# A change to a kernel

A Trainium2 kernel in raw Bass. Each change is traced through the code before it is run; then its result is given, and at the end why.

## The inputs

From the reference program:

~~~python
kernel_name = 'mk_gnn_preln_d1_gnn_r32_46c8c8'
_drawn_inputs = setup_inputs
def setup_inputs(seed: int=0):
    np.random.seed(seed)
    _w = jnp.asarray
    def _rec_inputs():
        import jax
        import jax.numpy as jnp
        _gk = jax.random.key(seed)
        x = -0.000202 + 1 * jax.random.normal(jax.random.fold_in(_gk, 1), (3125, 128), jnp.float32)
        _s = jax.random.randint(jax.random.fold_in(_gk, 2), (25000,), 0, 3125, jnp.int32)
        _d = jax.random.randint(jax.random.fold_in(_gk, 3), (25000,), 0, 3125, jnp.int32)
        _loop = jnp.arange(3125, dtype=jnp.int32)
        src = jnp.concatenate([_s, _d, _loop])
        dst = jnp.concatenate([_d, _s, _loop])
        _o = jnp.argsort(dst, stable=True)
        src = src[_o]
        dst = dst[_o]
        edge_type_32 = jax.random.randint(jax.random.fold_in(_gk, 12), (53125,), 0, 32, jnp.int32)
        edge_weight = jax.random.uniform(jax.random.fold_in(_gk, 13), (53125,), jnp.float32, 0.0, 1)
        return (x, src, dst, edge_type_32, edge_weight)
    x, src, dst, edge_type_32, edge_weight = _rec_inputs()
    def _L0_gnn_setup():
        import jax, jax.numpy as jnp
        import numpy as np
        import math
        N_NODES = 50000
        N_EDGES = 50000
        IN_CH = 128
        OUT_CH = 128
        N_REL = 32
        key = jax.random.key(seed)
        k1, k2, k3, k4, k5, k6 = jax.random.split(key, 6)
        x = jax.random.normal(k1, (N_NODES, IN_CH), dtype=jnp.float32)
        edge_index = jax.random.randint(k2, (2, N_EDGES), 0, N_NODES, dtype=jnp.int64)
        edge_type = jax.random.randint(k3, (N_EDGES,), 0, N_REL, dtype=jnp.int64)
        edge_norm = jax.random.uniform(k4, (N_EDGES,), dtype=jnp.float32)
        stdv = 1.0 / math.sqrt(IN_CH)
        weight_relation = jax.random.uniform(k5, (N_REL, IN_CH, OUT_CH), dtype=jnp.float32, minval=-stdv, maxval=stdv)
        root = jax.random.uniform(k6, (IN_CH, OUT_CH), dtype=jnp.float32, minval=-stdv, maxval=stdv)
        return {'x': x, 'weight_relation': weight_relation, 'root': root, 'edge_index': edge_index, 'edge_type': edge_type, 'edge_norm': edge_norm, 'dim': N_NODES}
    _L0_gnn_all = _L0_gnn_setup()
    _L0_gnn_in = {k: v for k, v in _L0_gnn_all.items() if k in ('weight_relation', 'root')}
    del _L0_gnn_all
    return {'x': x, 'src': src, 'dst': dst, 'edge_type_32': edge_type_32, 'edge_weight': edge_weight, 'L0_gnn_weight_relation': _L0_gnn_in['weight_relation'], 'L0_gnn_root': _L0_gnn_in['root']}
def setup_inputs(seed=0):
    import zlib
    import numpy as np
    out = dict(_drawn_inputs(seed))
    spreads = {}
    factors = {}
    for name, (base, spread) in spreads.items():
        noise = np.random.default_rng([zlib.crc32(name.encode()), seed]).standard_normal(out[name].shape)
        drawn = base * np.exp(spread * noise) if base else spread * noise
        out[name] = jnp.asarray(drawn.astype(out[name].dtype))
    for name, factor in factors.items():
        out[name] = (out[name] * factor).astype(out[name].dtype)
    return out
~~~

## The kernel

This version passes the check below.

~~~python
import math
import numpy as np
import concourse.bass as bass
from concourse import mybir
F32 = mybir.dt.float32
F32R = mybir.dt.float32r
I32 = mybir.dt.int32
U32 = mybir.dt.uint32
ALU = mybir.AluOpType
ACT = mybir.ActivationFunctionType
AX = mybir.AxisListType
P = 128
NODES, FEAT, RELS, EDGES = 3125, 128, 32, 53125
EPS = 1e-5
GROUPS = -(-NODES // P)
FULL_GROUPS, TAIL_NODES = NODES // P, NODES % P
COLS = -(-EDGES // P)
SLOTS = 512
IN_ROWS = COLS * P // SLOTS
FULL_IN_ROWS, TAIL_EDGES = EDGES // SLOTS, EDGES % SLOTS
FOUR, PART = 4, P // 4
BLK = IN_ROWS
assert IN_ROWS * SLOTS == COLS * P and IN_ROWS - FULL_IN_ROWS == 1
ROW_BITS = 17
SEG_ONE = 4096
assert NODES * RELS < 2 ** ROW_BITS and NODES < SEG_ONE
KEY_BASE = 0x40000000
SECOND_KEY = float(2 ** 65)
PAD_KEY = 1.7014118e38
SEG_TYPES = 12
FIRST_ROWS = NODES * SEG_TYPES
STEPS = ((0, 8), (8, 4), (12, 8), (20, 8), (28, 4))
STEP_TYPES = 8
BANK = 512
BANK_TYPES = BANK // FEAT
assert sum(n for _, n in STEPS) == RELS and all(n % BANK_TYPES == 0 for _, n in STEPS)
STAGE = 4
HBANK, HBANKS = 4, 4
BATCH = 4
BODY = 8
RING = 104
X_PARTS = 3
LAPS = COLS // RING
COPY_LAG, TURN_LAG, OUT_LAG = 2, 3, 5
SPARE = (7, 6)
LAP_BODIES = RING // BODY
assert COLS == LAPS * RING and RING % BODY == 0 and BODY == 2 * BATCH
MRING, SRING = 8, 4
assert BODY % MRING == 0
ACT_EVERY, ACT_AHEAD = 5, 3
FLAG_AT = 52
COPY_AHEAD = 2
SHARE = 3
MISS = 1e-6
def windows():
    n = COLS // FOUR
    k = np.arange(n + 1)
    ways = np.array([math.lgamma(n + 1) - math.lgamma(i + 1) - math.lgamma(n - i + 1) for i in k])
    shares = np.arange(1, 4096) / 4096
    at_most = []
    for q in shares:
        chances = np.ones(1)
        for rank in range(FOUR):
            p = sum(math.comb(FOUR, i) * q ** i * (1 - q) ** (FOUR - i) for i in range(rank + 1, FOUR + 1))
            chances = np.convolve(chances, np.exp(ways + k * math.log(p) + (n - k) * math.log(max(1 - p, 1e-300))))
        at_most.append(np.cumsum(chances))
    at_most = np.array(at_most)
    top = [float(shares[np.argmax(at_most[:, c] <= MISS)]) if at_most[-1, c] <= MISS else 1.0
           for c in range(COLS)]
    seam = SEG_TYPES / RELS
    def node(q):
        return NODES * (q / seam if q < seam else (1 - q) / (1 - seam))
    found = []
    for c in range(COLS):
        low, high = 1 - top[COLS - 1 - c], top[c]
        at = [node(low), node(high)] + ([float(NODES)] if low < seam < high else [])
        found.append((max(0, int(min(at))) // 2 * 2, min(NODES + 1, int(max(at)) // 2 * 2 + 2)))
    return found
def build(nc, x, src, dst, edge_type, edge_weight, w_rel, root, limits, out):
    table_rows = nc.dram_tensor("table", (NODES * RELS, FEAT), F32, kind="Internal").ap()
    first_rows = table_rows[0:FIRST_ROWS, :]
    first_table = first_rows.rearrange("(n r) f -> n (r f)", r=SEG_TYPES)
    second_table = table_rows[FIRST_ROWS:, :].rearrange("(n r) f -> n (r f)", r=RELS - SEG_TYPES)
    window = windows()
    units = [(t0, n, g) for t0, n in STEPS for g in range(GROUPS)]
    UNITS = len(units)
    FIRST_UNITS = GROUPS * sum(t0 < SEG_TYPES for t0, _ in STEPS)
    prods = [0]
    for _, n, _ in units:
        prods.append(prods[-1] + n // BANK_TYPES)
    WIDE = max(b - a for a, b in window)
    banks = [(b * BANK, min(GROUPS * P, (b + 1) * BANK)) for b in range(-(-GROUPS * P // BANK))]
    last_col = [max(c for c, (a, e) in enumerate(window) if a < hi and e > lo) for lo, hi in banks]
    done = sorted(range(len(banks)), key=lambda b: (last_col[b], -b))
    early_col = {u: i for i, u in enumerate(range(FLAG_AT + SHARE - 1, UNITS, SHARE))}
    EARLY = len(early_col)
    early_banks = [b for b in range(len(banks)) if b < HBANK]
    assert all(hi <= early_banks[-1] * BANK + BANK for _, hi in window[:EARLY])
    act_cols = list(range(EARLY + ACT_AHEAD, COLS, ACT_EVERY))
    dve_cols = [c for c in range(COLS) if c not in act_cols]
    from contextlib import ExitStack
    ctx = ExitStack()
    with ctx:
        def sb(name, shape, dt=F32):
            return ctx.enter_context(nc.sbuf_tensor(name, shape, dt))
        def sem(name):
            return ctx.enter_context(nc.semaphore(name))
        x_sb = sb("x_sb", [P, GROUPS, FEAT])
        iota = sb("iota", [P, GROUPS * P])
        ident = sb("ident", [P, P])
        w_hi = sb("w_hi", [P, RELS * FEAT], F32R)
        w_lo = sb("w_lo", [P, RELS * FEAT], F32R)
        root_hi = sb("root_hi", [P, FEAT], F32R)
        root_lo = sb("root_lo", [P, FEAT], F32R)
        hT_hi = sb("hT_hi", [P, GROUPS * P], F32R)
        hT_lo = sb("hT_lo", [P, GROUPS * P], F32R)
        stage = sb("stage", [P, STAGE, STEP_TYPES * FEAT])
        key = sb("key", [P, 2, SLOTS])
        wgt = sb("wgt", [P, SLOTS])
        swap = sb("swap", [P, 2, SLOTS // 2], I32)
        kept = sb("kept", [P, SLOTS // 2])
        row_idx = sb("row_idx", [P, COLS], U32)
        ring_idx = sb("ring_idx", [P, RING], U32)
        src_abs = sb("src_abs", [P, COLS])
        seg_s = sb("seg_s", [P, COLS])
        place = sb("place", [P, COLS])
        turned = sb("turned", [P, COLS])
        tmp_i = sb("tmp_i", [P, COLS], I32)
        limit = sb("limit", [P, 2, COLS])
        late = sb("late", [P, 2])
        late_i = sb("late_i", [1, 1], I32)
        outside = sb("outside", [P, 1])
        long_f = sb("long_f", [1, 1])
        long_i = sb("long_i", [1, 1], I32)
        stats = sb("stats", [P, GROUPS, 6])
        mean_var = sb("mean_var", [P, GROUPS, 2])
        dev = sb("dev", [P, GROUPS])
        rstd = sb("rstd", [P, GROUPS])
        shift = sb("shift", [P, GROUPS])
        m_hi = sb("m_hi", [P, MRING, FEAT], F32R)
        m_lo = sb("m_lo", [P, MRING, FEAT], F32R)
        sel = sb("sel", [P, SRING, WIDE], F32R)
        act_sel = w_hi[:, 0:2 * WIDE].rearrange("p (s c) -> p s c", c=WIDE)
        dist = stage[:, 2:4, :].rearrange("p s c -> p (s c)")
        one = sb("one", [P, 1])
        ring = sb("ring", [P, RING * FEAT])
        rows = ring[:, :].rearrange("p (s f) -> p s f", f=FEAT)
        w_raw = ring[:, 0:RELS * FEAT]
        h_raw = ring[:, 4096:4096 + GROUPS * P].rearrange("p (g f) -> p g f", f=FEAT)
        hT_raw = ring[:, 7296:7296 + GROUPS * P]
        e_all = ring[:, 10496:10496 + 5 * SLOTS]
        e_w = e_all[0:IN_ROWS, 0:SLOTS]
        e_stage = stage[0:IN_ROWS, :, :].rearrange("p s c -> p (s c)").bitcast(I32)
        e_int = e_stage[:, 0:3 * SLOTS].rearrange("p (a c) -> p a c", c=SLOTS)
        e_seg, e_turn, e_place = (e_all[0:IN_ROWS, (1 + i) * SLOTS:(2 + i) * SLOTS] for i in range(3))
        e_hi = e_stage[:, 3 * SLOTS:4 * SLOTS]
        e_low = e_stage[:, 4 * SLOTS:5 * SLOTS]
        four_key = e_stage[:, 5 * SLOTS:8 * SLOTS].bitcast(F32)
        half_w, four_w = e_all[0:IN_ROWS, SLOTS:2 * SLOTS], e_all[0:IN_ROWS, 2 * SLOTS:4 * SLOTS]
        root_raw = e_all[:, 4 * SLOTS:4 * SLOTS + FEAT]
        psum = ctx.enter_context(nc.psum_tensor("psum", [P, 8, 512], F32))
        acc = psum[:, :, :].rearrange("p b c -> p (b c)")
        const_ready = sem("const_ready")
        pads_ready = sem("pads_ready")
        edges_in = sem("edges_in")
        weights_in = sem("weights_in")
        x_in = [sem(f"x_in{k}") for k in range(X_PARTS)]
        limit_in = sem("limit_in")
        w_in = [sem(f"w_in{q}") for q in range(len(STEPS))]
        root_in = sem("root_in")
        key_step = sem("key_step")
        four_step = sem("four_step")
        edges_t = sem("edges_t")
        sort_in = sem("sort_in")
        sort_step = sem("sort_step")
        ln_step = sem("ln_step")
        dev_ready = sem("dev_ready")
        h_ready = sem("h_ready")
        h_t = sem("h_t")
        hT_copied = sem("hT_copied")
        hT_hi_ready = sem("hT_hi_ready")
        hT_lo_ready = sem("hT_lo_ready")
        w_hi_ready = sem("w_hi_ready")
        w_lo_ready = sem("w_lo_ready")
        root_ready = sem("root_ready")
        prod_ready = sem("prod_ready")
        prod_copied = sem("prod_copied")
        stored = [sem(f"stored{s}") for s in range(STAGE)]
        late_ready = sem("late_ready")
        decode = sem("decode")
        turn = sem("turn")
        late_seen = sem("late_seen")
        stat_step = sem("stat_step")
        check = sem("check")
        sel_ready = sem("sel_ready")
        dist_ready = sem("dist_ready")
        act_sel_ready = sem("act_sel_ready")
        pass_summed = sem("pass_summed")
        outside_t = sem("outside_t")
        long_ready = sem("long_ready")
        sums_copied = sem("sums_copied")
        sums_turned = sem("sums_turned")
        idx_ready = sem("idx_ready")
        gathered = [sem(f"gathered{k}") for k in range(2)]
        batch_begun = sem("batch_begun")
        hi_ready = sem("hi_ready")
        col_ready = sem("col_ready")
        col_summed = sem("col_summed")
        out_ready = sem("out_ready")
        out_stored = sem("out_stored")
        CHECKED = 4
        NSTEP = int(math.log2(SLOTS)) * (int(math.log2(SLOTS)) + 1) // 2
        SORT_OPS, FOUR_OPS = 6, 7
        block = ctx.enter_context(nc.Block())
        @block.sync
        def _(sp):
            sp.wait_ge(pads_ready, 3)
            for i, a in enumerate((src, dst, edge_type)):
                sp.dma_start(e_int[0:FULL_IN_ROWS, i, :],
                             a[0:FULL_IN_ROWS * SLOTS].rearrange("(p c) -> p c", c=SLOTS)).then_inc(edges_in, 16)
            per = FULL_GROUPS // X_PARTS
            sp.wait_ge(pads_ready, 4)
            for k in range(X_PARTS):
                sp.dma_start(x_sb[:, k * per:(k + 1) * per, :],
                             x[k * per * P:(k + 1) * per * P, :].rearrange("(g p) f -> p g f", p=P)).then_inc(x_in[k], 16)
            sp.dma_start(x_sb[0:TAIL_NODES, FULL_GROUPS, :], x[FULL_GROUPS * P:NODES, :]).then_inc(x_in[-1], 16)
            for q, (t0, n) in enumerate(STEPS):
                sp.dma_start(w_raw[:, t0 * FEAT:(t0 + n) * FEAT].rearrange("d (r o) -> d r o", o=FEAT),
                             w_rel[t0:t0 + n].rearrange("r d o -> d r o")).then_inc(w_in[q], 16)
            for u, (t0, n, g) in enumerate(units):
                nodes = slice(g * P, min((g + 1) * P, NODES))
                table, t0 = (first_table, t0) if t0 < SEG_TYPES else (second_table, t0 - SEG_TYPES)
                sp.wait_ge(prod_copied, prods[u + 1])
                sp.dma_start(table[nodes, t0 * FEAT:(t0 + n) * FEAT],
                             stage[0:nodes.stop - nodes.start, u % STAGE, 0:n * FEAT]).then_inc(stored[u % STAGE], 16)
            for k, b in enumerate(done):
                g = b * BANK // P
                sp.wait_ge(out_ready, k + 1)
                if g < FULL_GROUPS:
                    sp.dma_start(out[g * P:(g + 4) * P, :].rearrange("(g p) f -> p g f", p=P),
                                 x_sb[:, g:g + 4, :]).then_inc(out_stored, 16)
                else:
                    sp.dma_start(out[g * P:NODES, :], x_sb[0:TAIL_NODES, g, :]).then_inc(out_stored, 16)
            for s in range(STAGE):
                sp.wait_ge(stored[s], 16 * len(range(s, UNITS, STAGE)))
            sp.wait_ge(out_stored, 16 * len(banks))
        @block.gpsimd
        def _(pool):
            nc.gpsimd.memset(ident[:], 0.0).then_inc(const_ready, 1)
            pool.wait_ge(const_ready, 1)
            nc.gpsimd.affine_select(out=ident[:], in_=ident[:], compare_op=ALU.not_equal, fill=1.0, base=0,
                                    pattern=[[-1, P]], channel_multiplier=1).then_inc(const_ready, 1)
            nc.gpsimd.memset(key[:, :, COLS:SLOTS], PAD_KEY).then_inc(const_ready, 1)
            nc.gpsimd.memset(wgt[:, COLS:SLOTS], 0.0).then_inc(const_ready, 1)
            nc.gpsimd.iota(iota[:], pattern=[[1, GROUPS * P]], base=0, channel_multiplier=0,
                           allow_small_or_imprecise_dtypes=True).then_inc(const_ready, 1)
            nc.gpsimd.memset(one[:], 1.0).then_inc(const_ready, 1)
            def w_low(q):
                c = slice(STEPS[q][0] * FEAT, sum(STEPS[q]) * FEAT)
                pool.wait_ge(w_hi_ready, q + 1)
                nc.gpsimd.tensor_tensor(w_lo[:, c], w_raw[:, c], w_hi[:, c], ALU.subtract).then_inc(w_lo_ready, 1)
            w_low(0)
            pool.wait_ge(ln_step, 3)
            for g in range(GROUPS):
                nc.gpsimd.tensor_scalar(h_raw[:, g, :], x_sb[:, g, :], rstd[:, g:g + 1], shift[:, g:g + 1],
                                        ALU.mult, ALU.add).then_inc(h_ready, 1)
            for c in range(-(-GROUPS // 4)):
                pool.wait_ge(hT_hi_ready, c + 1)
                s = slice(c * 512, min(GROUPS * P, (c + 1) * 512))
                nc.gpsimd.tensor_tensor(hT_lo[:, s], hT_raw[:, s], hT_hi[:, s], ALU.subtract).then_inc(hT_lo_ready, 1)
            for q in range(1, len(STEPS)):
                w_low(q)
            pool.wait_ge(root_ready, 1)
            nc.gpsimd.tensor_tensor(root_lo[:], root_raw, root_hi[:], ALU.subtract).then_inc(root_ready, 1)
            pool.wait_ge(late_ready, 1)
            nc.gpsimd.partition_all_reduce(late[:, 1:2], late[:, 0:1], P, bass.bass_isa.ReduceOp.max).then_inc(late_seen, 1)
            pool.wait_ge(late_seen, 1)
            nc.gpsimd.tensor_copy(late_i[:], late[0:1, 1:2]).then_inc(late_seen, 1)
            pool.wait_ge(late_seen, 2)
            is_late = pool.value_load(late_i[0:1, 0:1], min_val=0, max_val=1)
            def table_stored(units):
                for s in range(STAGE):
                    pool.wait_ge(stored[s], 16 * len(range(s, units, STAGE)))
            table_stored(FIRST_UNITS)
            pool.wait_ge(idx_ready, 1)
            pool.wait_ge(w_lo_ready, len(STEPS))
            pool.wait_ge(root_ready, 2)
            pool.wait_ge(h_t, -(-GROUPS // 4))
            pool.wait_ge(hT_lo_ready, -(-GROUPS // 4))
            def gather(b0, from_rows=table_rows):
                for s in range(b0 * BATCH, (b0 + 1) * BATCH):
                    nc.gpsimd.indirect_dma_start(
                        out=rows[:, s, :], out_offset=None, in_=from_rows,
                        in_offset=bass.IndirectOffsetOnAxis(ap=ring_idx[:, s:s + 1], axis=0),
                    ).then_inc(gathered[b0 % 2], 16)
            PER_LAP = RING // BATCH
            def first_lap(b, from_rows):
                if b >= 2:
                    pool.wait_ge(gathered[b % 2], 16 * BATCH * (b // 2))
                gather(b, from_rows)
            with pool.If(is_late > 0):
                table_stored(UNITS)
                for b in range(PER_LAP):
                    first_lap(b, table_rows)
            with pool.Else():
                for b in range(PER_LAP):
                    first_lap(b, first_rows)
            table_stored(UNITS)
            with pool.Fori(1, LAPS) as lap:
                for b in range(PER_LAP):
                    if b % 2 == 0:
                        pool.wait_ge(idx_ready, (lap - 1) * (RING // BODY) + b // 2 + 2)
                    pool.wait_ge(gathered[b % 2], lap * (16 * BATCH * PER_LAP // 2) + 16 * BATCH * (b // 2))
                    pool.sem_inc(batch_begun, 1)
                    gather(b)
        @block.scalar
        def _(act):
            act.wait_ge(pads_ready, 3)
            for i, a in enumerate((src, dst, edge_type)):
                act.dma_start(e_int[FULL_IN_ROWS:IN_ROWS, i, 0:TAIL_EDGES],
                              a[FULL_IN_ROWS * SLOTS:EDGES].rearrange("(p c) -> p c", p=1)).then_inc(edges_in, 16)
            act.dma_start(e_w[0:FULL_IN_ROWS, :],
                          edge_weight[0:FULL_IN_ROWS * SLOTS].rearrange("(p c) -> p c", c=SLOTS)).then_inc(weights_in, 16)
            act.dma_start(e_w[FULL_IN_ROWS:IN_ROWS, 0:TAIL_EDGES],
                          edge_weight[FULL_IN_ROWS * SLOTS:EDGES].rearrange("(p c) -> p c", p=1)).then_inc(weights_in, 16)
            act.dma_start(root_raw, root).then_inc(root_in, 16)
            act.dma_start(limit[:], limits.partition_broadcast(P)).then_inc(limit_in, 16)
            def w_high(q):
                c = slice(STEPS[q][0] * FEAT, sum(STEPS[q]) * FEAT)
                act.wait_ge(w_in[q], 16)
                nc.scalar.activation(w_hi[:, c], w_raw[:, c], ACT.Copy).then_inc(w_hi_ready, 1)
            w_high(0)
            act.wait_ge(ln_step, 1)
            nc.scalar.activation(dev[:], rstd[:], ACT.Sqrt).then_inc(dev_ready, 1)
            for c in range(-(-GROUPS // 4)):
                s = slice(c * 512, min(GROUPS * P, (c + 1) * 512))
                n = s.stop - s.start
                act.wait_ge(h_t, c + 1)
                nc.scalar.activation(hT_raw[:, s], psum[:, c % 4, 0:n], ACT.Relu).then_inc(hT_copied, 1)
                nc.scalar.activation(hT_hi[:, s], psum[:, c % 4, 0:n], ACT.Relu).then_inc(hT_hi_ready, 1)
            act.wait_ge(edges_t, 2)
            def copy_unit(u):
                n = units[u][1]
                if u % 4 == 3 and u // 4 + 1 < len(STEPS):
                    w_high(u // 4 + 1)
                if u == 4 * len(STEPS) - 1:
                    act.wait_ge(root_in, 16)
                    nc.scalar.activation(root_hi[:], root_raw, ACT.Copy).then_inc(root_ready, 1)
                if u >= STAGE:
                    act.wait_ge(stored[u % STAGE], 16 * (u // STAGE))
                for k in range(n // BANK_TYPES):
                    act.wait_ge(prod_ready, prods[u] + k + 1)
                    nc.scalar.activation(stage[:, u % STAGE, k * BANK:(k + 1) * BANK],
                                         psum[:, HBANK + (prods[u] + k) % HBANKS, :], ACT.Copy).then_inc(prod_copied, 1)
            for u in range(FLAG_AT):
                copy_unit(u)
            def high(t, slot, u, first):
                if u % BATCH == 0:
                    act.wait_ge(gathered[u // BATCH], t * (16 // 2) + (16 * BATCH))
                if not (first and u < MRING):
                    act.wait_ge(col_summed, t + (u - MRING + 1))
                nc.scalar.activation(m_hi[:, u % MRING, :], ring[:, bass.ds((slot + u) * FEAT, FEAT)],
                                     ACT.Copy, scale=wgt[:, bass.ds(t + u, 1)]).then_inc(hi_ready, 1)
            def act_select(n):
                c = act_cols[n]
                lo, hi = window[c]
                if n >= 2:
                    act.wait_ge(col_summed, act_cols[n - 2] + 1)
                if n:
                    act.wait_ge(act_sel_ready, n)
                nc.scalar.activation(dist[:, 0:hi - lo], iota[:, lo:hi], ACT.Square, scale=-1.0,
                                     bias=src_abs[:, c:c + 1]).then_inc(dist_ready, 1)
                act.wait_ge(dist_ready, n + 1)
                nc.scalar.activation(act_sel[:, n % 2, 0:hi - lo], dist[:, 0:hi - lo], ACT.Relu, scale=-1.0,
                                     bias=one[:]).then_inc(act_sel_ready, 1)
            act.wait_ge(const_ready, 6)
            act.wait_ge(decode, 7)
            act.wait_ge(long_ready, 1)
            is_long = act.value_load(long_i[0:1, 0:1], min_val=0, max_val=1)
            with act.If(is_long > 0):
                for u in range(FLAG_AT, UNITS):
                    copy_unit(u)
                for u in range(BODY):
                    high(0, 0, u, True)
                for lap in range(LAPS):
                    with act.Fori(max(1, lap * LAP_BODIES), (lap + 1) * LAP_BODIES) as body:
                        for u in range(BODY):
                            high(body * BODY, (body - lap * LAP_BODIES) * BODY, u, False)
            with act.Else():
                def weigh(c):
                    t = c // BODY * BODY
                    high(t, t % RING, c % BODY, c < BODY)
                for u in range(FLAG_AT, UNITS):
                    copy_unit(u)
                    if u + COPY_AHEAD in early_col:
                        weigh(early_col[u + COPY_AHEAD])
                for k in (2, 3):
                    act.wait_ge(stored[k], 16 * len(range(k, UNITS, STAGE)))
                for c in range(EARLY, COLS):
                    weigh(c)
                    if c + ACT_AHEAD in act_cols:
                        act_select(act_cols.index(c + ACT_AHEAD))
        @block.tensor
        def _(pe):
            pe.wait_ge(const_ready, 2)
            def to_partitions(bank, edges):
                for b in range(COLS // BLK):
                    last = nc.tensor.transpose(psum[:, bank, b * BLK:(b + 1) * BLK],
                                               edges[:, b * P:(b + 1) * P], ident[0:IN_ROWS, 0:IN_ROWS])
                last.then_inc(edges_t, 1)
            pe.wait_ge(four_step, 3 * FOUR_OPS - 2)
            to_partitions(6, four_key)
            pe.wait_ge(four_step, 3 * FOUR_OPS)
            to_partitions(7, four_w)
            for c in range(-(-GROUPS // 4)):
                if c >= 4:
                    pe.wait_ge(hT_hi_ready, c - 3)
                for g in range(4 * c, min(GROUPS, 4 * c + 4)):
                    pe.wait_ge(h_ready, g + 1)
                    last = nc.tensor.transpose(psum[:, c % 4, (g % 4) * P:(g % 4 + 1) * P], h_raw[:, g, :], ident[:])
                last.then_inc(h_t, 1)
            pe.wait_ge(sort_in, 2)
            def make_unit(u):
                t0, types, g = units[u]
                pe.wait_ge(w_lo_ready, u // GROUPS + 1)
                pe.wait_ge(hT_lo_ready, g // 4 + 1)
                nodes = slice(g * P, (g + 1) * P)
                for k in range(types // BANK_TYPES):
                    n = prods[u] + k
                    if n >= HBANKS:
                        pe.wait_ge(prod_copied, n - HBANKS + 1)
                    cols = slice(t0 * FEAT + k * BANK, t0 * FEAT + (k + 1) * BANK)
                    bank = psum[:, HBANK + n % HBANKS, :]
                    nc.tensor.matmul(bank, hT_hi[:, nodes], w_hi[:, cols], start=True, stop=False)
                    nc.tensor.matmul(bank, hT_hi[:, nodes], w_lo[:, cols], start=False, stop=False)
                    nc.tensor.matmul(bank, hT_lo[:, nodes], w_hi[:, cols], start=False, stop=True).then_inc(prod_ready, 1)
            for u in range(FLAG_AT):
                make_unit(u)
            pe.wait_ge(check, CHECKED)
            nc.tensor.matmul(psum[0:1, 3, 0:P], outside[:], ident[:], start=True, stop=True).then_inc(outside_t, 1)
            pe.wait_ge(root_ready, 2)
            pe.wait_ge(long_ready, 1)
            def start_sums(some):
                for lo, hi in (banks[b] for b in some):
                    for k, (r, h) in enumerate(((root_hi, hT_hi), (root_lo, hT_hi), (root_hi, hT_lo))):
                        nc.tensor.matmul(acc[:, lo:hi], r[:], h[:, lo:hi], start=(k == 0), stop=False,
                                         skip_group_check=True)
            start_sums(early_banks)
            def start_late_sums():
                pe.wait_ge(prod_copied, prods[UNITS])
                start_sums([b for b in range(len(banks)) if b not in early_banks])
            def add(lo, hi, chosen, c):
                for part in (m_hi, m_lo):
                    for b_lo, b_hi in banks:
                        a, e = max(lo, b_lo), min(hi, b_hi)
                        if a < e:
                            last = nc.tensor.matmul(acc[:, a:e], part[:, c % MRING, :],
                                                    chosen[:, a - lo:e - lo],
                                                    start=False, stop=False, skip_group_check=True)
                return last
            def turn_bank(k):
                lo, hi = banks[done[k]]
                pe.wait_ge(sums_copied, k + 1)
                if k >= 2:
                    pe.wait_ge(out_ready, k - 1)
                for a in range(0, hi - lo, P):
                    last = nc.tensor.transpose(psum[:, SPARE[k % 2], a:a + P], stage[:, k % 2, a:a + P], ident[:])
                last.then_inc(sums_turned, 1)
            is_long = pe.value_load(long_i[0:1, 0:1], min_val=0, max_val=1)
            with pe.If(is_long > 0):
                for u in range(FLAG_AT, UNITS):
                    make_unit(u)
                start_late_sums()
                with pe.Fori(0, COLS // BODY) as body:
                    for u in range(BODY):
                        for p, (lo, hi) in enumerate(banks):
                            n = u * len(banks) + p
                            pe.wait_ge(sel_ready, body * (BODY * len(banks)) + (n + 1))
                            add(lo, hi, sel[:, n % SRING, :], u).then_inc(pass_summed, 1)
                        pe.sem_inc(col_summed, 1)
                for k in range(len(banks)):
                    turn_bank(k)
            with pe.Else():
                def sum_column(c):
                    if c in act_cols:
                        n = act_cols.index(c)
                        pe.wait_ge(act_sel_ready, n + 1)
                        chosen = act_sel[:, n % 2, :]
                    else:
                        chosen = sel[:, dve_cols.index(c) % SRING, :]
                    pe.wait_ge(col_ready, c + 1)
                    add(*window[c], chosen, c).then_inc(col_summed, 1)
                for u in range(FLAG_AT, UNITS):
                    make_unit(u)
                    if u in early_col:
                        sum_column(early_col[u])
                start_late_sums()
                k = 0
                for c in range(EARLY, COLS):
                    sum_column(c)
                    while k < len(banks) and last_col[done[k]] + TURN_LAG <= c:
                        turn_bank(k)
                        k += 1
                for k in range(k, len(banks)):
                    turn_bank(k)
        @block.vector
        def _(dve):
            nc.vector.memset(e_int[96:IN_ROWS, 0:2, TAIL_EDGES:SLOTS], 0).then_inc(pads_ready, 1)
            nc.vector.memset(e_int[96:IN_ROWS, 2, TAIL_EDGES:SLOTS], RELS - 1).then_inc(pads_ready, 1)
            nc.vector.memset(e_w[96:IN_ROWS, TAIL_EDGES:SLOTS], 0.0).then_inc(pads_ready, 1)
            nc.vector.memset(x_sb[:, FULL_GROUPS, :], 0.0).then_inc(pads_ready, 1)
            dve.wait_ge(edges_in, 16 * 6)
            e_src, e_dst, e_typ = (e_int[:, i, :] for i in range(3))
            nc.vector.tensor_scalar(e_seg, e_typ, float(SEG_TYPES), None, ALU.is_ge).then_inc(key_step, 1)
            nc.vector.tensor_scalar(e_turn, e_src, -2.0, float(NODES - 1), ALU.mult, ALU.add).then_inc(key_step, 1)
            nc.vector.scalar_tensor_tensor(e_low[:], e_dst, float(SEG_TYPES), e_typ, ALU.mult, ALU.add).then_inc(key_step, 1)
            nc.vector.tensor_scalar(e_place, e_dst, float(RELS - 2 * SEG_TYPES), float(FIRST_ROWS - SEG_TYPES),
                                    ALU.mult, ALU.add).then_inc(key_step, 1)
            dve.wait_ge(key_step, 4)
            nc.vector.tensor_tensor(e_place, e_place, e_seg, ALU.mult).then_inc(key_step, 1)
            dve.wait_ge(key_step, 5)
            nc.vector.tensor_tensor(e_low[:], e_low[:], e_place, ALU.add).then_inc(key_step, 1)
            nc.vector.scalar_tensor_tensor(e_turn, e_turn, float(SEG_ONE), e_seg, ALU.add, ALU.mult).then_inc(key_step, 1)
            dve.wait_ge(key_step, 7)
            nc.vector.tensor_tensor(e_hi[:], e_src, e_turn, ALU.add).then_inc(key_step, 1)
            dve.wait_ge(key_step, 8)
            nc.vector.tensor_scalar(e_hi[:], e_hi[:], ROW_BITS, KEY_BASE, ALU.logical_shift_left,
                                    ALU.bitwise_or).then_inc(key_step, 1)
            dve.wait_ge(key_step, 9)
            nc.vector.tensor_tensor(e_hi[:], e_hi[:], e_low[:], ALU.bitwise_or).then_inc(key_step, 1)
            dve.wait_ge(key_step, 10)
            dve.wait_ge(weights_in, 32)
            in_key, in_w = e_hi.bitcast(F32), e_w
            def outer_inner(v, c):
                v = v[:, 0:SLOTS].rearrange("p (i u c) -> p i u c", u=4, c=c)
                return v[:, :, 0:4:3, :], v[:, :, 1:3, :]
            def in_two(v, c):
                v = v[:, 0:SLOTS].rearrange("p (i j h c) -> p i j h c", i=2, h=2, c=c)
                return v[:, :, :, 0, :], v[:, :, :, 1, :]
            def exchanged(v):
                lower = v[:, 0:18 * PART].rearrange("p (i u c) -> p i u c", u=9, c=PART)
                upper = v[:, PART:15 * PART].rearrange("p (i u c) -> p i u c", u=7, c=PART)
                return lower[:, :, 0:7:2, :], upper[:, :, 0:7:2, :]
            steps = (
                (outer_inner(in_key, PART), outer_inner(four_key, PART), outer_inner(in_w, PART), outer_inner(half_w, PART)),
                (in_two(four_key, 2 * PART), outer_inner(in_key, 2 * PART), in_two(half_w, 2 * PART), outer_inner(in_w, 2 * PART)),
                (in_two(in_key, PART), exchanged(four_key), in_two(in_w, PART), exchanged(four_w)))
            for i, ((ka, kb), (na, nb), (wa, wb), (va, vb)) in enumerate(steps):
                did = FOUR_OPS * i
                sw = swap[0:IN_ROWS, i % 2, :].rearrange("p (i u c) -> p i u c", i=ka.shape[1], c=ka.shape[3])
                if i:
                    dve.wait_ge(four_step, did)
                nc.vector.tensor_tensor(sw, ka, kb, ALU.is_gt).then_inc(four_step, 1)
                nc.vector.tensor_copy(va, wa).then_inc(four_step, 1)
                nc.vector.tensor_copy(vb, wb).then_inc(four_step, 1)
                nc.vector.tensor_tensor(na, ka, kb, ALU.min).then_inc(four_step, 1)
                nc.vector.tensor_tensor(nb, ka, kb, ALU.max).then_inc(four_step, 1)
                dve.wait_ge(four_step, did + 2)
                nc.vector.copy_predicated(va, sw, wb).then_inc(four_step, 1)
                dve.wait_ge(four_step, did + 3)
                nc.vector.copy_predicated(vb, sw, wa).then_inc(four_step, 1)
            for g in range(GROUPS):
                k = min(g * X_PARTS // FULL_GROUPS, X_PARTS - 1)
                dve.wait_ge(x_in[k], 32 if k == X_PARTS - 1 else 16)
                nc.vector.bn_stats(stats[:, g, :], x_sb[:, g, :]).then_inc(stat_step, 1)
            for g in range(GROUPS):
                dve.wait_ge(stat_step, g + 1)
                last = nc.vector.bn_aggr(mean_var[:, g, :], stats[:, g, :])
            last.then_inc(stat_step, 1)
            dve.wait_ge(stat_step, GROUPS + 1)
            nc.vector.tensor_scalar(rstd[:], mean_var[:, :, 1], EPS, None, ALU.add).then_inc(ln_step, 1)
            dve.wait_ge(const_ready, 4)
            dve.wait_ge(edges_t, 1)
            nc.vector.tensor_copy(key[:, 0, 0:COLS], psum[:, 6, 0:COLS]).then_inc(sort_in, 1)
            dve.wait_ge(edges_t, 2)
            nc.vector.tensor_copy(wgt[:, 0:COLS], psum[:, 7, 0:COLS]).then_inc(sort_in, 1)
            dve.wait_ge(dev_ready, 1)
            nc.vector.reciprocal(rstd[:], dev[:]).then_inc(ln_step, 1)
            dve.wait_ge(ln_step, 2)
            nc.vector.scalar_tensor_tensor(shift[:], mean_var[:, :, 0], -1.0, rstd[:], ALU.mult,
                                           ALU.mult).then_inc(ln_step, 1)
            dve.wait_ge(sort_in, 2)
            step = 0
            for m in range(1, int(math.log2(SLOTS)) + 1):
                for d in range(m - 1, -1, -1):
                    h = 2 ** d
                    mirror = d == m - 1
                    now, new = key[:, step % 2, :], key[:, (step + 1) % 2, :]
                    width = COLS if COLS % (2 * h) == 0 else SLOTS
                    def halves(v):
                        v = v[:, 0:width].rearrange("p (b c) -> p b c", c=2 * h)
                        return v[:, :, 0:h], (v[:, :, 2 * h - 1:h - 1:-1] if mirror else v[:, :, h:2 * h])
                    (ka, kb), (na, nb), (wa, wb) = halves(now), halves(new), halves(wgt[:, :])
                    sw = swap[:, step % 2, 0:width // 2].rearrange("p (b c) -> p b c", c=h)
                    kp = kept[:, 0:width // 2].rearrange("p (b c) -> p b c", c=h)
                    did = SORT_OPS * step
                    if step:
                        dve.wait_ge(sort_step, did - 1)
                    nc.vector.tensor_tensor(sw, ka, kb, ALU.is_gt).then_inc(sort_step, 1)
                    if step:
                        dve.wait_ge(sort_step, did)
                    nc.vector.tensor_copy(kp, wa).then_inc(sort_step, 1)
                    nc.vector.tensor_tensor(na, ka, kb, ALU.min).then_inc(sort_step, 1)
                    dve.wait_ge(sort_step, did + 2)
                    nc.vector.copy_predicated(wa, sw, wb).then_inc(sort_step, 1)
                    nc.vector.tensor_tensor(nb, ka, kb, ALU.max).then_inc(sort_step, 1)
                    dve.wait_ge(sort_step, did + 4)
                    nc.vector.copy_predicated(wb, sw, kp).then_inc(sort_step, 1)
                    step += 1
            assert step == NSTEP
            dve.wait_ge(sort_step, SORT_OPS * NSTEP)
            final = key[:, NSTEP % 2, 0:COLS]
            nc.vector.tensor_scalar(late[:, 0:1], final[:, RING - 1:RING], SECOND_KEY, None,
                                    ALU.is_ge).then_inc(late_ready, 1)
            ubits, bits = final.bitcast(U32), final.bitcast(I32)
            nc.vector.tensor_scalar(ring_idx[:], ubits[:, 0:RING], 2 ** ROW_BITS - 1, None,
                                    ALU.bitwise_and).then_inc(idx_ready, 1)
            nc.vector.tensor_scalar(row_idx[:], ubits, 2 ** ROW_BITS - 1, None, ALU.bitwise_and).then_inc(decode, 1)
            nc.vector.tensor_scalar(tmp_i[:], bits, ROW_BITS, 2 * SEG_ONE - 1, ALU.logical_shift_right,
                                    ALU.bitwise_and).then_inc(decode, 1)
            dve.wait_ge(decode, 2)
            nc.vector.tensor_scalar(seg_s[:], tmp_i[:], float(SEG_ONE), None, ALU.is_ge).then_inc(decode, 1)
            dve.wait_ge(decode, 3)
            nc.vector.scalar_tensor_tensor(place[:], seg_s[:], -float(SEG_ONE), tmp_i[:], ALU.mult,
                                           ALU.add).then_inc(decode, 1)
            dve.wait_ge(decode, 4)
            nc.vector.tensor_scalar(turned[:], place[:], -2.0, float(NODES - 1), ALU.mult, ALU.add).then_inc(decode, 1)
            dve.wait_ge(decode, 5)
            nc.vector.tensor_tensor(turned[:], turned[:], seg_s[:], ALU.mult).then_inc(decode, 1)
            dve.wait_ge(decode, 6)
            nc.vector.tensor_tensor(src_abs[:], turned[:], place[:], ALU.add).then_inc(decode, 1)
            dve.wait_ge(decode, 7)
            dve.wait_ge(limit_in, 16)
            nc.vector.tensor_tensor(turned[:], limit[:, 0, :], src_abs[:], ALU.subtract).then_inc(check, 1)
            nc.vector.tensor_tensor(place[:], src_abs[:], limit[:, 1, :], ALU.subtract).then_inc(check, 1)
            dve.wait_ge(check, 2)
            nc.vector.tensor_tensor(turned[:], turned[:], place[:], ALU.max).then_inc(check, 1)
            dve.wait_ge(check, 3)
            nc.vector.tensor_reduce(outside[:], turned[:], AX.X, ALU.max).then_inc(check, 1)
            def low(t, slot, u):
                dve.wait_ge(hi_ready, t + (u + 1))
                if u % BATCH == 0:
                    dve.wait_ge(gathered[u // BATCH], t * (16 // 2) + (16 * BATCH))
                nc.vector.scalar_tensor_tensor(
                    m_lo[:, u % MRING, :], ring[:, bass.ds((slot + u) * FEAT, FEAT)],
                    wgt[:, bass.ds(t + u, 1)], m_hi[:, u % MRING, :], ALU.mult, ALU.subtract).then_inc(col_ready, 1)
            def select(c, slot, lo, hi):
                return nc.vector.tensor_scalar(sel[:, slot, 0:hi - lo], iota[:, lo:hi],
                                               src_abs[:, bass.ds(c, 1)], None, ALU.is_equal)
            def next_rows(t, slot):
                nc.vector.tensor_copy(ring_idx[:, bass.ds(slot, BODY)],
                                      row_idx[:, bass.ds(t + RING, BODY)]).then_inc(idx_ready, 1)
            def copy_bank(k):
                lo, hi = banks[done[k]]
                dve.wait_ge(col_summed, last_col[done[k]] + 1)
                if k < 2:
                    dve.wait_ge(stored[k], 16 * len(range(k, UNITS, STAGE)))
                else:
                    dve.wait_ge(sums_turned, k - 1)
                nc.vector.tensor_copy(stage[:, k % 2, 0:hi - lo], acc[:, lo:hi]).then_inc(sums_copied, 1)
            def out_bank(k):
                lo, hi = banks[done[k]]
                dve.wait_ge(sums_turned, k + 1)
                xs = x_sb[:, lo // P:hi // P, :].rearrange("p g f -> p (g f)")
                nc.vector.tensor_tensor(xs, psum[:, SPARE[k % 2], 0:hi - lo], xs, ALU.add).then_inc(out_ready, 1)
            dve.wait_ge(outside_t, 1)
            nc.vector.tensor_reduce(long_f[:], psum[0:1, 3, 0:P], AX.X, ALU.max).then_inc(check, 1)
            dve.wait_ge(check, CHECKED + 1)
            nc.vector.tensor_scalar(long_i[:], long_f[:], 0.0, None, ALU.is_gt).then_inc(long_ready, 1)
            dve.wait_ge(long_ready, 1)
            is_long = dve.value_load(long_i[0:1, 0:1], min_val=0, max_val=1)
            with dve.If(is_long > 0):
                for lap in range(LAPS):
                    start = lap * LAP_BODIES
                    def long_body(body, first):
                        t, slot = body * BODY, (body - lap * LAP_BODIES) * BODY
                        for u in range(BODY):
                            low(t, slot, u)
                            for p, (lo, hi) in enumerate(banks):
                                n = u * len(banks) + p
                                if not (first and n < SRING):
                                    dve.wait_ge(pass_summed, body * (BODY * len(banks)) + (n - SRING + 1))
                                select(t + u, n % SRING, lo, hi).then_inc(sel_ready, 1)
                        if lap < LAPS - 1:
                            next_rows(t, slot)
                    if lap == 0:
                        long_body(0, True)
                        start = 1
                    with dve.Fori(start, (lap + 1) * LAP_BODIES) as body:
                        long_body(body, False)
                for k in range(len(banks)):
                    copy_bank(k)
                    out_bank(k)
            with dve.Else():
                copied = turned_out = 0
                for c, (lo, hi) in enumerate(window):
                    if c in dve_cols:
                        n = dve_cols.index(c)
                        if n >= SRING:
                            dve.wait_ge(col_summed, dve_cols[n - SRING] + 1)
                        select(c, n % SRING, lo, hi).then_inc(sel_ready, 1)
                    low(c // BODY * BODY, c // BODY * BODY % RING, c % BODY)
                    if c % BODY == BODY - 1 and c < COLS - RING:
                        next_rows(c - BODY + 1, (c - BODY + 1) % RING)
                    if copied < len(banks) and last_col[done[copied]] + COPY_LAG <= c:
                        copy_bank(copied)
                        copied += 1
                    if turned_out < copied and last_col[done[turned_out]] + OUT_LAG <= c:
                        out_bank(turned_out)
                        turned_out += 1
                for k in range(turned_out, len(banks)):
                    if k >= copied:
                        copy_bank(k)
                    out_bank(k)
_INS = ["x", "src", "dst", "edge_type_32", "edge_weight", "L0_gnn_weight_relation", "L0_gnn_root"]
def kernel(**inputs):
    import concourse.bacc as bacc
    from concourse.bass_utils import run_bass_kernel_spmd as run
    nc = bacc.Bacc("TRN2", target_bir_lowering=False, num_devices=1)
    arrays, args = {}, []
    for name in _INS:
        a = np.ascontiguousarray(inputs[name])
        arrays[f"in_{name}"] = a
        args.append(nc.dram_tensor(f"in_{name}", a.shape, mybir.dt.from_np(a.dtype), kind="ExternalInput").ap())
    arrays["limits"] = np.array([[lo for lo, _ in windows()], [hi - 1 for _, hi in windows()]], np.float32)
    args.append(nc.dram_tensor("limits", arrays["limits"].shape, F32, kind="ExternalInput").ap())
    out = nc.dram_tensor("out_0", (NODES, FEAT), F32, kind="ExternalOutput").ap()
    build(nc, *args, out)
    return run(nc, [arrays], core_ids=[0]).results[0]["out_0"]
~~~

## The check

Each version is built for the chip and then run in the instruction-level simulator with its race detector on. The run must end, and the outputs must be finite and agree with the reference within bounds. A version can fail by a data race, a semaphore race, a deadlock, NaN or inf, wrong values, a read of memory that it has not written, or a refusal by the build. The simulator fills memory that was never written with NaN and refuses most reads of bytes that still belong to an earlier tile.

## Change 1, to the kernel above

~~~diff
--- before.py
+++ after.py
@@ -48,9 +48,9 @@
 MRING, SRING = 8, 4
 assert BODY % MRING == 0
 ACT_EVERY, ACT_AHEAD = 5, 3
-FLAG_AT = 52
+FLAG_AT = 57
 COPY_AHEAD = 2
-SHARE = 3
+SHARE = 2
 MISS = 1e-6
 def windows():
     n = COLS // FOUR
~~~

### Trace

1. The diff has two hunks lines.
 - `FLAG_AT = 57` (was 52): the unit at which the scalar and tensor queues stop to wait for the flag. It touches `psum` banks 4 to 7, `stage`, `prod_ready`, `prod_copied` and `early_col`.
 - `SHARE = 2` (was 3): the spacing of early columns. It touches `early_col`, `EARLY`, `act_cols`, `dve_cols`, `m_hi`, `hi_ready` and `col_ready`. No buffer changes shape.

2. Constants. GROUPS = 25 and UNITS = 5*25 = 125. `range(FLAG_AT + SHARE - 1, UNITS, SHARE)` is 58, 60, ..., 124, so EARLY = 34, with column 0 at unit 58 and column 33 at unit 124. Before it was 54, 57, ..., 123, so 24 columns.

3. Does the builder assert on early windows still hold? Four early banks give 2048 nodes. Column 33 sits near rank 33 of 416; a share q with 416q minus about 4.75 deviations equal to 33 is near 0.17, and q/0.375*3125 is near 1400. `hi <= early_banks[-1] * BANK + BANK` holds by a wide margin.

4. Do the side jobs in `copy_unit` still fall before the flag? `w_high` comes at u = 3, 7, 11, 15 and the root copy at u = 19. Both queues run `range(FLAG_AT)` and then FLAG_AT to UNITS, so the `prods` counts stay matched. The flag matmul writes bank 3 while units use banks 4 to 7. This closes on `HBANK + n % HBANKS`.

5. Are the first columns weighed before they are summed? The scalar queue runs `for u in range(FLAG_AT, UNITS): copy_unit(u)` and `if u + COPY_AHEAD in early_col: weigh(early_col[u + COPY_AHEAD])`. The first trip is u = 57, which looks up 59: absent. u = 58 looks up 60: column 1. u = 60 gives column 2; a middle trip, u = 90, gives 92, column 17; u = 122 gives 124, column 33. Column 0 needs u = 56, which belongs to the earlier loop without `weigh`. The next loop starts at EARLY = 34. So column 0 is never weighed. In the old version u = 52 looked up 54 and reached column 0.

6. What does the missing call take along? In `high`, `if u % BATCH == 0: act.wait_ge(gathered[u // BATCH], ...)` is the only wait for the gather. For columns 0 to 3 it sits in column 0's call. The first `weigh` is now `high(0, 0, 1, True)`: u = 1 skips the `gathered` wait and `first and u < MRING` skips `col_summed`. It reads `ring[:, 128:256]` at once.

7. Does another edge order that read after the gather into `rows[:, 1, :]`? The scalar queue has waited on `decode`, `const_ready`, `long_ready`, `prod_ready` and `stored`. `long_ready` comes from the vector queue, which at that point has not waited on `gathered`; the tensor queue's matmuls precede any column. The gpsimd queue signals nothing after its gathers except `gathered`. Its own waits before gathering include `table_stored(50)`, `idx_ready`, `w_lo_ready`, `root_ready`, `h_t` and `hT_lo_ready`, none of which follow this read. So the read and the indirect DMA write are unordered both ways. The Trainium skill's DMA page says only the full completion count means that data has landed. Columns 2 and 3 share the fault; column 4 waits on `gathered[1]`.

8. What follows downstream? `low(0)` waits `hi_ready >= 1`, which column 1's copy satisfies, then `gathered[0] >= 64`, and reads `m_hi[:, 0, :]`, which nothing has written. That would be NaN. It lies causally after both the column 1 read and the slot 1 gather, so the race is met first.

9. Does the count ever recover? `hi_ready` would total 415, while `low` for column 415 waits for 416. That would hang, but only at the last column. Meanwhile `low(c)` for c >= 1 waits for one copy more than it needs, which is harmless apart from this end.

10. Selection columns: `act_cols` starts at 37, and `weigh(34)` triggers `act_select(0)` after the `stored` waits for slots 2 and 3. This closes on `c + ACT_AHEAD in act_cols`.

11. Weighing: the lost column 0 call certainly removes the scalar queue's wait for the first gather batch. The unordered access to `ring` slots 1 to 3 comes ahead of the unwritten `m_hi` read, the NaN and the final hang. The forecast is a data race; should the detector not see the gather pair, the unwritten `m_hi` slot would show next.

Verdict before the run: it fails with a data race (chance of passing: 2 in 100).

### Result

The version read memory that it had not written, or went out of bounds.

~~~text
RuntimeError: Attempt to read data for sbuf tensor m_hi (id: 38) accessed memory that's uninitialized
~~~

## Trying a fix

Steps 5 and 8 found this fault. `m_hi` is the buffer whose slot 0 `low(0)` reads, and column 0, at unit 58, would need `weigh` at u = 56, before FLAG_AT = 57. The start of `early_col` must respect COPY_AHEAD = 2, whatever SHARE is.

~~~diff
--- before.py
+++ after.py
@@ -93,5 +93,5 @@
     last_col = [max(c for c, (a, e) in enumerate(window) if a < hi and e > lo) for lo, hi in banks]
     done = sorted(range(len(banks)), key=lambda b: (last_col[b], -b))
-    early_col = {u: i for i, u in enumerate(range(FLAG_AT + SHARE - 1, UNITS, SHARE))}
+    early_col = {u: i for i, u in enumerate(range(FLAG_AT + COPY_AHEAD, UNITS, SHARE))}
     EARLY = len(early_col)
     early_banks = [b for b in range(len(banks)) if b < HBANK]
~~~

The early columns now sit at units 59, 61, ..., 123, so u = 57 weighs column 0 and u = 121 weighs column 32. EARLY is 33 on every queue, and the later loop takes 33 to 415, which gives 416 increments of `hi_ready`. The first `gathered` wait returns. Selection columns move to 36, 41, ..., 411, all derived from EARLY. The remaining risk is an ordering at the denser spacing; ring waits by column number should cover it. Chance of passing: 93 in 100.

The patched version passed the check.

The pass bears out the forecast: the run ends and its values agree with the reference; the patched version was not run on a chip. The patch cures the fault, since column 0 is weighed again, and it keeps both changed constants. It gives up one early column, 33 against 34, where the starting kernel had 24. Both constants ran together, so neither is proven alone.

## Why change 1 failed

The rule comes from the code: every early column must be keyed at a unit that the scalar queue's `weigh` loop can look up, so the first key may not lie below `FLAG_AT + COPY_AHEAD`. The starting kernel was protected only because `SHARE - 1` equalled `COPY_AHEAD`.

A chip would be harmed (not run): column 0 would use stale bytes, and the last column's wait on `hi_ready` would never be met.

The trace in hindsight. Steps 5, 8 and 9 reach the fault, its unwritten slot and the final hang, and their counts hold. The step that misjudged the outcome is 8, repeated in 11: "It lies causally after both the column 1 read and the slot 1 gather, so the race is met first." It assumed that an unordered pair is reported before a later unwritten read, which was not checked.

The code does leave column 1's `ring` read unordered with the gather, as step 7 says, but the run reported no race, and whether the detector would have is not shown. Step 7's "Columns 2 and 3 share the fault", repeated in step 11 as "slots 1 to 3", is false: their copies come after `copy_unit(60)` or later, whose `prod_ready` the tensor queue raises only after `sum_column(0)` at unit 58 has waited on `col_ready`, and `low(0)` raises that after its own `gathered[0]` wait. Step 7's "The gpsimd queue signals nothing after its gathers except `gathered`" is also false: the later laps run `pool.sem_inc(batch_begun, 1)`. No queue waits on `batch_begun`, so it orders nothing here.

The read in `low(0)` needed no timing: nothing on the taken path writes its slot before it, whatever the order, so it was the certain failure and should have ranked first. The patched version has neither fault, because column 0's call brings back its write and the `gathered[0]` wait.

Step 1's "two hunks lines" is one hunk with two changed lines.

To carry over. When a change moves a loop's start or stride, evaluate the first key of every table looked up with an offset and check that some trip of the loop reaches it. Rank a read that no schedule can find written above a race that the detector might or might not report.
